# A change to a kernel

A Trainium2 kernel in raw Bass. Each change is traced through the code before it is run; then its result is given, and at the end why.

## The inputs

From the reference program:

~~~python
kernel_name = 'mk_sandwich_d1_jaxref_r2_9a5a61'
~~~

The reference program's inputs, by name, type and shape:

~~~text
L0_attn_x: float32 [2, 4096, 512]
L0_attn_w_qkv: float32 [1536, 512]
L0_attn_w_proj: float32 [512, 512]
L0_attn_b_proj: float32 [512]
L0_ffn_Wq: float32 [512, 512]
L0_ffn_Wk: float32 [512, 512]
L0_ffn_Wv: float32 [512, 512]
L0_ffn_Wqa: float32 [512, 64]
L0_ffn_Wqb: float32 [64, 512]
L0_ffn_Wka: float32 [512, 64]
L0_ffn_Wkb: float32 [64, 512]
L0_ffn_Wg1a: float32 [512, 16]
L0_ffn_Wg1b: float32 [16, 512]
L0_ffn_bg1: float32 [512]
L0_ffn_Wg2a: float32 [512, 16]
L0_ffn_Wg2b: float32 [16, 512]
L0_ffn_bg2: float32 [512]
L0_ffn_We: float32 [512, 4]
L0_ffn_Wga: float32 [512, 64]
L0_ffn_Wgb: float32 [64, 512]
L0_ffn_norm_w: float32 [64]
L0_ffn_Wo: float32 [512, 512]
~~~

## The kernel

This version passes the check below. Parts that the changes do not touch are left out, as marked.

~~~python
import concourse.bass as bass
from concourse import mybir
from contextlib import ExitStack
BATCH, SEQ, C = 2, 4096, 512
P = 128
KT = C // P
TILES = SEQ // P
GT = 4
GROUPS = TILES // GT
ALL = BATCH * TILES
ALL_GROUPS = BATCH * GROUPS
H1, D1 = 16, 32
H2, D2 = 8, 64
PAIRS = H2 // 2
NEXP = 4
# ... lines 16 to 19 left out
HALF = P // 2
# ... lines 21 to 41 left out
def sandwich_kernel(nc, x_d, wqkv_d, wproj_d, bproj_d, wb_d, wl_d, ws_d, wo_d, nw_d, consts_d, out_d):
# ... lines 43 to 52 left out
    with ExitStack() as ctx:
# ... lines 54 to 65 left out
        ident16 = sb("ident16", P, dt=f16)
# ... lines 67 to 102 left out
        qz, xn = cut(C), cut(2, C, dt=f16)
        xnT, qz16 = cut(2, KT, P, dt=f16), cut(2, KT, P, dt=f16)
# ... lines 105 to 112 left out
        q1T, k1T, q2T, k2T = cut(PAIRS, P), cut(PAIRS, P), cut(PAIRS, P), cut(PAIRS, P)
        assert cursor[0] <= REGION, cursor
        am1, am2 = cut(2, PAIRS, P, own=1), cut(2, PAIRS, P, own=1)
        sil, x1 = cut(2, C, own=1), cut(2, C, own=1)
        state0, statex = cut(PAIRS, P, own=1), cut(PAIRS, NEXP * D2, own=1)
        carry0, carryx = cut(PAIRS, P, own=1), cut(PAIRS, NEXP * D2, own=1)
        osum, osq = cut(C, own=1), cut(C, own=1)
# ... lines 120 to 141 left out
        og, og16, ogT = sb("og", C), sb("og16", 2, C, dt=f16), sb("ogT", 2, KT, P, dt=f16)
        junk = sb("junk", C)
        same_c, same_d = sb("same_c", P), sb("same_d", P, dt=f16)
        ones16 = sb("ones16", P, dt=f16)
        centred16, halves16 = sb("centred16", P, dt=f16), sb("halves16", 2, dt=f16)
        lab_i = sb("lab_i", P, dt=f16)
# ... lines 148 to 157 left out
        kmax, ksum, krec, kfac = sb("kmax", H2), sb("ksum", H2), sb("krec", H2), sb("kfac", H2)
        oms, oln, ors = sb("oms", H2), sb("oln", H2), sb("ors", H2)
        psum = ctx.enter_context(nc.psum_tensor("psum", [P, 8, 512], f32))
        bank = [psum[:, i, :] for i in range(8)]
        bank16 = [x.bitcast(f16) for x in bank]
        sems = {}
        def S(name):
            if name not in sems:
                sems[name] = ctx.enter_context(nc.semaphore(name))
# ... lines 167 to 182 stand in the diff
                S(name)
        def cur(n):
            return n + 2
        def prev(n):
            return n + 1
        def loads(n, p):
            return (n - p) * 8 + 16
        def wait_alone(eng, sem, value):
            eng.wait_ge(sem, value)
            eng.nop(nofuse=True)
# ... lines 193 to 196 left out
        def _(sp):
            def load_tile(u, slot):
                sp.dma_start(x4[:, slot, :], x_t[bass.ds(u, 1), :, :].rearrange("a p c -> (a p) c")).then_inc(S(f"x4{slot}_in"), 16)
            def load(j, p):
# ... lines 201 to 213 stand in the diff
            wait_alone(sp, S("xf_ok"), cur(0))
            load_tile(GT, 0)
            with sp.Fori(0, ALL_GROUPS - 2) as g:
                for t in range(1, GT + 1):
                    wait_alone(sp, S("xf_ok"), cur(g * GT + t))
                    load_tile(g * GT + t + GT, t % GT)
            for t in range(1, GT):
                wait_alone(sp, S("xf_ok"), cur((ALL_GROUPS - 2) * GT + t))
                load_tile((ALL_GROUPS - 1) * GT + t, t)
# ... lines 223 to 240 stand in the diff
        def _(pe):
            mm = nc.tensor.matmul
            for name in CREDITS["tensor"]:
                pe.sem_inc(S(name), 1)
            pe.wait_ge(S("setup"), 1)
            def mm3(out, lhs, rhs, start, stop):
                mm(out, lhs(0), rhs(0), start=start, stop=False)
                mm(out, lhs(0), rhs(1), start=False, stop=False)
                return mm(out, lhs(1), rhs(0), start=False, stop=stop)
            def den(n, p, b, ahead=True, back=True):
                pe.wait_ge(S(f"qb{p}_in"), loads(n, p))
                if back:
                    pe.wait_ge(S("sel_ok"), (n - 2) * 4 + 4)
                if ahead:
                    pe.wait_ge(S("carry_ok"), n)
                for g in range(KT):
                    last = mm(bank[0][:, g * P:(g + 1) * P], kden[:, b, g, :], qb[:, p, g, :], start=True, stop=True)
                last.then_inc(S("den_pe"), 1)
            def y_mm(n, b):
                pe.wait_ge(S("qz_ok"), cur(n))
                mm(bank[0], ones16[:, :], bias16[:, :], start=True, stop=False)
# ... lines 262 to 279 stand in the diff
                            lambda x: xnT[:, x, g, :], g == 0, g == KT - 1)
                last.then_inc(S("low_pe"), 1)
            def route(n):
                pe.wait_ge(S("am1_ok"), prev(n))
                for g in range(KT):
                    last = mm3(bank[2][:, 0:NEXP], lambda x: xnT[:, x, g, :], lambda x: wl[:, x, g, 2 * P:],
                               g == 0, g == KT - 1)
# ... lines 287 to 294 stand in the diff
                mm(out, low[:, which, :], ws[:, 0, k, :], start=True, stop=False)
                return mm(out, low[:, which, :], ws[:, 1, k, :], start=False, stop=True)
# ... lines 297 to 303 stand in the diff
            def wide(n, where, w0, done):
                for g in range(KT):
                    last = mm3(bank[where], lambda x: xnT[:, x, g, :], lambda x: wb[:, x, g, w0:w0 + C], g == 0, g == KT - 1)
                last.then_inc(S(done), 1)
            def project_v(n):
                pe.wait_ge(S("carry1_ok"), prev(n))
                wide(n, 1, 2 * C, "v_pe")
            def project_k2(n, back):
                pe.wait_ge(S("carry_ok"), prev(n))
                if back:
# ... lines 314 to 327 left out
            def cumulate(n, back):
# ... lines 329 to 332 left out
                pe.wait_ge(S("same_ok"), cur(n))
                pe.wait_ge(S("hm_ok"), cur(n))
# ... lines 335 to 339 left out
            def half_sums(n):
                pe.wait_ge(S("e1_ok"), cur(n))
                for pr in range(PAIRS):
                    f = slice(pr * P, (pr + 1) * P)
                    for x in range(2):
                        mm(bank[1][:, pr * 10:pr * 10 + 2], ls16[:, x, 0, f], halves16[:, :], start=(x == 0), stop=(x == 1))
                    for x in range(2):
                        last = mm(bank[1][:, pr * 10 + 2:pr * 10 + 10], ls16[:, x, 1, f],
                                  hm[:, :, :].rearrange("p e h -> p (e h)"), start=(x == 0), stop=(x == 1))
                last.then_inc(S("sum_pe"), 1)
            def transposes(n):
                pe.wait_ge(S("sil_ok"), cur(n))
                for src, where, ready in ((q1g, 5, "q1g_ok"), (k1g, 2, "k1g_ok"), (q2g, 4, "q2g_ok"), (k2g, 6, "k2g_ok")):
# ... lines 353 to 355 left out
                    last.then_inc(S("tr_pe"), 1)
            def scores(n, path):
# ... lines 358 to 364 left out
                last.then_inc(S("a_pe"), 1)
            def state_products(n, p, ahead):
                pe.wait_ge(S("vm_ok"), cur(n))
                pe.wait_ge(S("exs_ok"), cur(n))
                for pr in range(PAIRS):
                    for odd in range(2):
                        h = 2 * pr + odd
                        mm(psum[odd * D2:odd * D2 + D2, 1, pr * D2:(pr + 1) * D2],
                           k1g[:, h * D2:(h + 1) * D2], v[:, p, h * D2:(h + 1) * D2], start=True, stop=True)
                pe.wait_ge(S("e2_ok"), cur(n))
                if ahead:
                    pe.wait_ge(S("x1_ok"), cur(n + 1))
                for pr in range(PAIRS):
                    for odd in range(2):
                        h = 2 * pr + odd
                        last = mm(psum[odd * D2:odd * D2 + D2, 3 * (pr // 2), (pr % 2) * 256:(pr % 2) * 256 + 256],
# ... lines 381 to 387 stand in the diff
                pe.wait_ge(S("carry_ok"), cur(n))
                if front:
                    pe.wait_ge(S("ldiff_ok"), cur(n + 1))
                for half in (1, 0):
                    if half == 0 and front:
                        pe.wait_ge(S("v_ok"), cur(n + 1))
                    for r in range(2):
                        for odd in range(2):
                            h = slice(odd * D2, odd * D2 + D2)
# ... lines 397 to 442 stand in the diff
                    project_k(n, back)
                if ahead:
# ... lines 445 to 468 stand in the diff
                pe.wait_ge(S("xn8_ok"), cur(u))
                pe.wait_ge(S("xT4_full"), g * GT + max(t, 1))
                for k in range(KT):
                    for part in range(2):
                        at = (part * KT + k) * P
                        last = nc.tensor.transpose(bank16[t % 2][:, at:at + P],
                                                   xn8[:, p * GT + t, part * C + k * P:part * C + (k + 1) * P], ident16[:, :])
                last.then_inc(S("xT4_pe"), 1)
            def keys(g, p, t):
                u = g * GT + t
                pe.wait_ge(S("xT4_full"), cur(u))
                pe.wait_ge(S("kl_ok"), prev(u))
# ... lines 481 to 483 left out
                last.then_inc(S("k_pe"), 1)
            def queries(g, p, m):
# ... lines 486 to 491 left out
                last.then_inc(S("q_pe"), 1)
# ... lines 493 to 524 left out
            def mixing(b):
# ... lines 526 to 531 left out
                for g in range(KT):
                    mm(bank[MIX_BANKS[b][g]], ctxT[b][:, g, :], wproj[:, g, :], start=True, stop=True).then_inc(S("mix_pe"), 1)
# ... lines 534 to 544 left out
            group(ALL_GROUPS - 1, 1, final=True, ahead=False)
# ... lines 546 to 548 left out
            mixing(0)
            den(0, 0, 0, ahead=False, back=False)
            context(1)
# ... lines 552 to 558 stand in the diff
            with pe.Fori(2, TILES - 2, 2) as n:
                step(n, 0, 0)
                step(n + 1, 1, 0)
# ... lines 562 to 564 left out
            with pe.Fori(TILES, ALL - 2, 2) as n:
                step(n, 0, 1)
                step(n + 1, 1, 1)
            step(ALL - 2, 0, 1)
            step(ALL - 1, 1, 1, ahead=False)
            step(ALL, 0, 1, front=False, ahead=False)
            step(ALL + 1, 1, 1, front=False, back=False, ahead=False)
        @block.scalar
        def _(act):
# ... lines 574 to 578 left out
            for k in range(KT):
                act.wait_ge(S(f"wqk{k}_in"), 16)
                ac(wqk[:, 0, k, :], w_in[:, k, :], ACT.Copy, scale=W_SCALE).then_inc(S("wqk_high"), 1)
# ... lines 582 to 585 left out
                ac(lnv[:, k, :], ss[:, k, :], ACT.Ln, bias=eps[:, :], scale=1.0 / C).then_inc(S(f"lnv{k}_ok"), 1)
                act.wait_ge(S(f"lnv{k}_ok"), n + 1)
                ac(rstd[:, k, :], lnv[:, k, :], ACT.Exp, scale=-0.5).then_inc(S(f"rstd{k}"), 1)
# ... lines 589 to 595 stand in the diff
                ac(xb[:, p, :], xb[:, p, :], ACT.Identity, bias=xmean[:, p, :], scale=-1.0).then_inc(S("xc_ok"), 1)
            def ahead_norm1(n):
                act.wait_ge(S("y_pe"), cur(n))
                rstd_of(n, 0, bank[0], eps_y)
            def ahead_norm2(n, p):
# ... lines 601 to 612 stand in the diff
                ac(xr[:, p, :], x1[:, p, :], ACT.Identity, bias=xmean[:, p, :]).then_inc(S("x1m_ok"), 1)
            def ahead_z(n):
                act.wait_ge(S("den_pe"), cur(n))
                ac(bank[0], bank[0], ACT.Ln, bias=eps_z[:, :]).then_inc(S("zln_ok"), 1)
                act.wait_ge(S("zln_ok"), n + 1)
                ac(bank[0], bank[0], ACT.Exp, scale=-1.0).then_inc(S("z_ok"), 1)
            def front_low(n):
                act.wait_ge(S("low_pe"), cur(n))
                act.wait_ge(S("q2_pe"), prev(n))
                up, down = slice(0, LORA), slice(LORA, P)
# ... lines 623 to 625 left out
                ac(low[down, 3, :], parts[down, 1, :], ACT.Copy, scale=LOW_SCALE).then_inc(S("low1_ok"), 1)
            def front_label(n):
                act.wait_ge(S("lab_ok"), n + 1)
                act.wait_ge(S("rx_pe"), prev(n))
                ac(lab_i[:, :], ident16[:, :], ACT.Copy, scale=lab[:, :]).then_inc(S("labi_ok"), 1)
            def front_router(n):
                act.wait_ge(S("ldiff_ok"), cur(n))
                ac(lexp[:, :], ldiff[:, :], ACT.Exp, scale=1.0 / W_SCALE, accum_out=lsum[:, :]).then_inc(S("lexp_ok"), 1)
            def front_gates(n, part):
                if part == 1:
                    act.wait_ge(S("abs_ok"), cur(n))
                    ac(gch, gch, ACT.Exp, scale=-1.0).then_inc(S("ex_ok"), 1)
                    act.wait_ge(S("ex_ok"), cur(n))
                    ac(gch, gch, ACT.Ln, bias=1.0).then_inc(S("ln_ok"), 1)
                    return
                act.wait_ge(S("g_pe"), cur(n))
                act.wait_ge(S("ls_ok"), prev(n))
                ac(gch, psum[:, 4:7, :].rearrange("p a b -> p (a b)"), ACT.Abs).then_inc(S("abs_ok"), 1)
# ... lines 644 to 649 left out
            def front_v(n, p):
                act.wait_ge(S("v_pe"), cur(n))
                ac(v[:, p, :], bank[1], ACT.Copy, scale=1.0 / W_SCALE).then_inc(S("v_ok"), 1)
# ... lines 653 to 655 left out
            def front_exps(n):
                act.wait_ge(S("cum1_pe"), cur(n))
                act.wait_ge(S("tr_pe"), n * 4 + 1)
                act.wait_ge(S("u_pe"), prev(n))
                ac(ep1, bank[1], ACT.Exp, scale=1.0 / LS_SCALE)
                ac(em1, bank[1], ACT.Exp, scale=-1.0 / LS_SCALE).then_inc(S("e1_ok"), 1)
                act.wait_ge(S("cum_pe"), cur(n))
                ac(ep2, bank[3], ACT.Exp, scale=1.0 / LS_SCALE)
                ac(em2, bank[3], ACT.Exp, scale=-1.0 / LS_SCALE).then_inc(S("e2_ok"), 1)
            def front_exs(n, p):
                act.wait_ge(S("sum_pe"), cur(n))
                act.wait_ge(S("state_ok"), prev(n))
                ac(exs[:, p, :, :, :].rearrange("p a b c -> p (a b c)"), bank[1][:, 0:PAIRS * 10], ACT.Exp,
                   scale=1.0 / LS_SCALE).then_inc(S("exs_ok"), 1)
            def front_transposed(n):
                act.wait_ge(S("inter_pe"), prev(n))
                act.wait_ge(S("a_pe"), n * 2 + 1)
                to_cols(n, q1T, 5, 0, "q1T_ok")
# ... lines 674 to 677 left out
            def back_square(n):
                act.wait_ge(S("osum_ok"), cur(n))
                act.wait_ge(S("oms_ok"), prev(n))
                ac(osq, osum, ACT.Square).then_inc(S("osq_ok"), 1)
            def back_rms(n):
# ... lines 683 to 693 stand in the diff
            def step(n, p, front=True, back=True, tail=True, ahead=True):
                m, t = n - 1, n - 2
                if front:
# ... lines 697 to 736 stand in the diff
                act.wait_ge(S("xlnv_ok"), u + 1)
                ac(rstd1[:, :], lnv1[:, :], ACT.Exp, scale=-0.5).then_inc(S("xrstd_ok"), 1)
            def full4(g, p, t):
                act.wait_ge(S("xT4_pe"), cur(g * GT + t))
                ac(xT4[:, p, :, :, t * P:(t + 1) * P].rearrange("p x k c -> p (x k) c"),
                   bank16[t % 2].rearrange("p (k c) -> p k c", k=2 * KT), ACT.Copy).then_inc(S("xT4_full"), 1)
            def key_high(u):
                act.wait_ge(S("k_pe"), cur(u))
                act.wait_ge(S("moment_pe"), prev(u))
                act.wait_ge(S("kacc_ok"), prev(u))
                ac(k16[:, 0, :], bank[2], ACT.Relu).then_inc(S("kh_ok"), 1)
            def query(g, m):
                if m == 0:
                    act.wait_ge(S("q4_out"), g * (16 * GT) + 1)
                act.wait_ge(S("q_pe"), g * KT + m + 2)
                ac(q4[:, :, m, :], bank[3].rearrange("p (t c) -> p t c", t=GT), ACT.Relu,
                   scale=1.0 / W_SCALE).then_inc(S("q_read"), 1)
            def high(u, slot, moments_before=None):
                act.wait_ge(S("xf_ok"), cur(u))
                if moments_before is not None:
                    act.wait_ge(S("moment_pe"), prev(moments_before))
                ac(xn8[:, slot, 0:C], xf, ACT.Copy).then_inc(S("xh_ok"), 1)
            def store_q(g):
                wait_alone(act, S("q_read"), g * KT + KT + 1)
                for t in range(GT):
                    act.dma_start(q_g[bass.ds(g, 1), t, :, :].rearrange("a p c -> (a p) c"),
                                  q4[:, t, :, :].rearrange("p a b -> p (a b)")).then_inc(S("q4_out"), 16)
# ... lines 764 to 777 left out
            def keep_moments(b):
                act.wait_ge(S("moment_pe"), cur(b * TILES + TILES - 1))
# ... lines 780 to 783 left out
            def mixed(b):
                act.wait_ge(S("ctx_ok"), (6, 8)[b])
                for g in range(KT):
                    act.wait_ge(S("mix_pe"), b * KT + g + 1)
                    ac(mix_f[:, b, g, :], bank[MIX_BANKS[b][g]], ACT.Copy, scale=rk[:, b, g:g + 1]).then_inc(S("mix_f_ok"), 1)
# ... lines 789 to 799 left out
                group(g + 1, 1)
            group(ALL_GROUPS - 2, 0, more=False)
            group(ALL_GROUPS - 1, 1, ahead=False, more=False)
# ... lines 803 to 813 stand in the diff
                step(n, 0)
                step(n + 1, 1)
            step(ALL - 2, 0)
            step(ALL - 1, 1, ahead=False)
            step(ALL, 0, front=False, ahead=False)
            step(ALL + 1, 1, front=False, back=False, ahead=False)
            for p in range(2):
                wait_alone(act, S("out_ok"), cur(ALL - 2 + p))
                act.dma_start(out_p[bass.ds(ALL // 2 - 1, 1), p, :, :].rearrange("a p c -> (a p) c"),
                               ob[:, p, :]).then_inc(S(f"out{p}"), 16)
        @block.gpsimd
        def _(pool):
# ... lines 826 to 893 left out
            def add_keys(u, b):
                pool.wait_ge(S("kl_ok"), cur(u))
                pool.wait_ge(S("kacc_ok"), prev(u))
                nc.gpsimd.tensor_tensor(kacc[b], kacc[b], k16, ALU.add).then_inc(S("kacc_ok"), 1)
            def back_am(n):
                pool.wait_ge(S("am2_ok"), cur(n))
                pool.wait_ge(S("am1_ok"), cur(n))
                nc.gpsimd.tensor_tensor(am1[:, :, :, :], am1[:, :, :, :], am2[:, :, :, :], ALU.add).then_inc(S("am_ok"), 1)
            def front_vm(n, p):
                pool.wait_ge(S("v_ok"), cur(n))
                pool.wait_ge(S("hm_ok"), cur(n))
                wait_alone(pool, S("u_pe"), prev(n))
                for e in range(NEXP):
                    last = nc.gpsimd.tensor_scalar(vm[:, e, :], v[:, p, :], m4[:, p, e:e + 1], 1.0, ALU.mult, ALU.mult)
                last.then_inc(S("vm_ok"), 1)
            def front_k2(n):
                pool.wait_ge(S("kfac_ok"), n + 1)
                nc.gpsimd.tensor_tensor(kd.rearrange("p (h d) -> p h d", h=H2), kd.rearrange("p (h d) -> p h d", h=H2),
                                        kfac[:, :].unsqueeze(2).to_broadcast([P, H2, D2]), ALU.mult).then_inc(S("kr_ok"), 1)
                pool.wait_ge(S("e2_ok"), cur(n))
                pool.wait_ge(S("kr_ok"), cur(n))
                nc.gpsimd.tensor_tensor(k2g, kd, em2, ALU.mult).then_inc(S("k2g_ok"), 1)
            def front_state(n):
                pool.wait_ge(S("decay_ok"), n + 1)
                pool.wait_ge(S("inter_pe"), prev(n))
                pool.wait_ge(S("carry_ok"), prev(n))
                pool.wait_ge(S("vm_ok"), cur(n))
                nc.gpsimd.tensor_tensor(state0, carry0, decay[:, :, 0].unsqueeze(2).to_broadcast([P, PAIRS, P]), ALU.mult)
# ... lines 922 to 927 stand in the diff
                if front:
# ... lines 929 to 934 stand in the diff
                high, low_part = (mix[1][:, x].rearrange("p a b -> p (a b)") for x in range(2))
                then_step(nc.gpsimd.tensor_scalar(src, src, W_SCALE, 1.0, ALU.mult, ALU.mult))
                then_step(nc.gpsimd.tensor_scalar(high, src, 1.0, 1.0, ALU.mult, ALU.mult))
                nc.gpsimd.tensor_tensor(low_part, src, high, ALU.subtract).then_inc(S("mix1_ok"), 2)
# ... lines 939 to 942 left out
            for t in range(ALL):
# ... lines 944 to 959 left out
        def _(dve):
# ... lines 961 to 981 left out
            def heads(ap):
                return ap.rearrange("p (h d) -> p h d", h=H2)
            def wide(ap, n):
                return ap.unsqueeze(2).to_broadcast([ap.shape[0], ap.shape[1], n])
            def split(n, dst, src, high, done):
                ve.tensor_copy(dst[:, 0], src).then_inc(S(high), 1)
                dve.wait_ge(S(high), n + 1)
                ve.tensor_tensor(dst[:, 1], src, dst[:, 0], ALU.subtract).then_inc(S(done), 1)
            def ahead_residual(n, p, again=True):
                if again:
                    dve.wait_ge(S("x1m_ok"), n)
                dve.wait_ge(S("rstd0"), n + 1)
                dve.wait_ge(S("xc_ok"), cur(n))
                ve.scalar_tensor_tensor(x1[:, p, :], bank[0], rstd[:, 0, :], xb[:, p, :], ALU.mult, ALU.subtract).then_inc(S("x1_ok"), 1)
            def ahead_low(n, p):
                dve.wait_ge(S("xnh_ok"), cur(n))
                ve.scalar_tensor_tensor(xn[:, 1], x1[:, p, :], rstd[:, 1, :], xn[:, 0], ALU.mult, ALU.subtract).then_inc(S("xn_ok"), 1)
# ... lines 999 to 1023 left out
            def back_carry(n, reset):
                if reset:
                    ve.memset(carryx, 0.0).then_inc(S("carry_ok"), 1)
                    return
                for half in range(2):
                    last = ve.tensor_tensor(carryx[:, 2 * half:2 * half + 2, :], bank[3 * half].rearrange("p (r c) -> p r c", r=2),
                                            statex[:, 2 * half:2 * half + 2, :], ALU.add)
                last.then_inc(S("carry_ok"), 1)
# ... lines 1032 to 1045 left out
            def front_low(n):
# ... lines 1047 to 1054 left out
                ve.scalar_tensor_tensor(low[up, 3, :], parts[down, 1, :], LOW_SCALE, low[down, 3, :], *minus).then_inc(S("low_ok"), 1)
            def front_router(n):
# ... lines 1057 to 1061 left out
                ve.tensor_scalar(ldiff[:, :], logits, lmax[:, :], None, ALU.subtract).then_inc(S("ldiff_ok"), 1)
            def front_label(n):
                dve.wait_ge(S("lscore_ok"), n + 1)
                ve.reduce_max(lab[:, :], lscore[:, :], X).then_inc(S("lab_ok"), 1)
            def front_onehot(n, p):
                dve.wait_ge(S("lab_ok"), n + 1)
                dve.wait_ge(S("vm_ok"), prev(n))
                ve.tensor_scalar(m4[:, p, :], score, lab[:, :], None, ALU.is_equal).then_inc(S("m4_ok"), 1)
                dve.wait_ge(S("m4_ok"), n + 1)
                dve.wait_ge(S("sum_pe"), prev(n))
                ve.tensor_tensor(hm[:, :, :], wide(m4[:, p, :], 2), halves.unsqueeze(1).to_broadcast([P, NEXP, 2]), ALU.mult).then_inc(S("hm_ok"), 1)
            def front_prob(n):
                dve.wait_ge(S("lexp_ok"), cur(n))
                ve.reciprocal(rr[:, :], lsum[:, :]).then_inc(S("rr_ok"), 1)
                dve.wait_ge(S("rr_ok"), n + 1)
                ve.tensor_scalar(rq[:, :], rr[:, :], D2 ** -0.5, None, ALU.mult).then_inc(S("rq_ok"), 1)
# ... lines 1078 to 1084 stand in the diff
                dve.wait_ge(S("ln_ok"), cur(n))
                dve.wait_ge(S("sum_pe"), prev(n))
# ... lines 1087 to 1094 stand in the diff
                ve.scalar_tensor_tensor(flat(ls16[:, 1]), flat(logsig[:, 0:2, :]), LS_SCALE, flat(ls16[:, 0]),
                                        ALU.mult, ALU.subtract).then_inc(S("lsl_ok"), 1)
            def front_kmax(n):
                dve.wait_ge(S("k2_pe"), cur(n))
                ve.reduce_max(kmax[:, :], heads(bank[3]), X).then_inc(S("kmax_ok"), 1)
            def front_kdiff(n):
                dve.wait_ge(S("kmax_ok"), n + 1)
                dve.wait_ge(S("kr_ok"), prev(n))
                dve.wait_ge(S("k2g_ok"), prev(n))
                ve.tensor_tensor(heads(kd), heads(bank[3]), wide(kmax[:, :], D2), ALU.subtract).then_inc(S("kd_ok"), 1)
            def front_kfac(n):
                dve.wait_ge(S("ke_ok"), cur(n))
                ve.reduce_sum(ksum[:, :], heads(kd), X).then_inc(S("ksum_ok"), 1)
                dve.wait_ge(S("ksum_ok"), n + 1)
                ve.reciprocal(krec[:, :], ksum[:, :]).then_inc(S("krec_ok"), 1)
                dve.wait_ge(S("krec_ok"), n + 1)
                ve.tensor_scalar(kfac[:, :], krec[:, :], rr[:, :], None, ALU.mult).then_inc(S("kfac_ok"), 1)
            def front_gated_1(n):
                dve.wait_ge(S("e1_ok"), cur(n))
                dve.wait_ge(S("q1_pe"), cur(n))
                ve.scalar_tensor_tensor(q1g, bank[5], D2 ** -0.5 / W_SCALE, ep1, ALU.mult, ALU.mult).then_inc(S("q1g_ok"), 1)
# ... lines 1116 to 1121 left out
            def front_decay(n, p):
                dve.wait_ge(S("exs_ok"), cur(n))
                dve.wait_ge(S("state_ok"), prev(n))
                ve.tensor_tensor(decay[:, :, :], exs[:, 1 - p, :, :, 1], exs[:, p, :, :, 0], ALU.mult).then_inc(S("decay_ok"), 1)
            def ahead_qz(n, p, b):
                dve.wait_ge(S("z_ok"), cur(n))
# ... lines 1128 to 1131 left out
            def ahead_qz_split(n):
                dve.wait_ge(S("qzf_ok"), n + 1)
                dve.wait_ge(S("y_pe"), prev(n))
                split(n, qz16.rearrange("p x a b -> p x (a b)"), qz[:, :], "qzh_ok", "qz_ok")
# ... lines 1136 to 1152 stand in the diff
                dve.wait_ge(S("x1m_ok"), cur(n))
                ve.scalar_tensor_tensor(ob[:, p, :], bank[7], rstd[:, 2, :], xr[:, p, :], ALU.mult, ALU.add).then_inc(S("out_ok"), 1)
            def step(n, p, b, front=True, back=True, tail=True, ahead=True, reset=False):
                m, mp, t = n - 1, 1 - p, n - 2
                if back:
                    back_masks(m)
                    back_carry1(m, reset)
# ... lines 1160 to 1170 stand in the diff
                    back_select(m, mp)
                if front:
                    front_prob(n)
                    front_logsig(n)
                if back:
                    back_join(m)
                if front:
# ... lines 1178 to 1205 stand in the diff
                ve.bn_stats(st1[:, :], x4[:, t, :]).then_inc(S("xst_ok"), 1)
                wait_alone(dve, S("xst_ok"), u + 1)
                ve.bn_aggr(mv1[:, :], st1[:, :]).then_inc(S("xmv_ok"), 1)
            def tile_normed(g, p, t):
                u = g * GT + t
                dve.wait_ge(S("xrstd_ok"), u + 1)
                ve.tensor_scalar(xf, x4[:, t, :], mv1[:, 0:1], rstd1[:, :], ALU.subtract, ALU.mult).then_inc(S("xf_ok"), 1)
                dve.wait_ge(S("xf_ok"), cur(u))
                dve.wait_ge(S("xh_ok"), cur(u))
                ve.tensor_tensor(xn8[:, p * GT + t, C:2 * C], xf, xn8[:, p * GT + t, 0:C], ALU.subtract).then_inc(S("xn8_ok"), 1)
            def key_low(u):
                dve.wait_ge(S("kh_ok"), cur(u))
                ve.scalar_tensor_tensor(k16[:, 1, :], bank[2], 0.0, k16[:, 0, :], ALU.max, ALU.subtract).then_inc(S("kl_ok"), 1)
# ... lines 1219 to 1228 left out
            def keep_moments(b):
                dve.wait_ge(S("moment_pe"), cur(b * TILES + TILES - 1))
# ... lines 1231 to 1298 left out
def layouts(i):
# ... lines 1300 to 1303 left out
    by_row = np.arange(C).reshape(2, 2, 2, D2).transpose(0, 2, 1, 3).reshape(C)
# ... lines 1305 to 1313 left out
        for rows in range(0, ROW_ONE, 2 * GLR):
# ... lines 1315 to 1356 left out
~~~

## The check

Each version is built for the chip and then run in the instruction-level simulator with its race detector on. The run must end, and the outputs must be finite and agree with the reference within bounds. A version can fail by a data race, a semaphore race, a deadlock, NaN or inf, wrong values, a read of memory that it has not written, or a refusal by the build. The simulator fills memory that was never written with NaN and refuses most reads of bytes that still belong to an earlier tile. The race detector takes semaphore waits and drains, with what follows from them, as order. Queue order serves between TensorE's matmuls and transposes, except in the row-tile case below; on another engine it does not order a compute instruction's write after an earlier compute instruction's read, whatever the distance. It also counts as data races, when nothing orders them, two engines on one PSUM bank and 32-partition quadrant, reads included; two matmuls from different row tiles of one tiling mode into one bank and quadrant; and two Pool instructions in which different Q7 cores both read or both write the same 16 partitions, the cores being counted from each operand's start partition. A wait on an engine's compute instruction covers its earlier compute instructions. Most reads of SBUF or PSUM bytes last written under another tensor's name are refused, padding included.

## Change 1, to the kernel above

~~~diff
--- before.py
+++ after.py
@@ -167,16 +167,16 @@
             return sems[name]
         CREDITS = {
             "scalar": ["xT4_full", "kh_ok", "q_read", "xh_ok",
-                       "xnT_ok", "low1_ok", "labi_ok", "lexp_ok", "abs_ok", "ex_ok", "ln_ok", "sig_ok",
+                       "low1_ok", "labi_ok", "lexp_ok", "abs_ok", "ex_ok", "ln_ok", "sig_ok",
                        "v_ok", "ke_ok", "e1_ok", "e2_ok", "exs_ok", "q1T_ok", "k1T_ok", "q2T_ok", "k2T_ok",
-                       "osq_ok", "ogT_ok", "z_ok", "xc_ok", "xnh_ok", "x1m_ok"],
+                       "osq_ok", "z_ok", "ogh_ok", "xc_ok", "xnh_ok", "x1m_ok"],
             "vector": ["xn8_ok", "xf_ok", "kl_ok", "low_ok", "x1_ok", "xn_ok", "am1_ok", "am2_ok", "carry1_ok", "carry_ok", "ldiff_ok",
                        "same_ok", "osum_ok", "ls_ok", "lsl_ok", "sil_ok", "kd_ok", "k1g_ok", "q1g_ok", "q2g_ok",
-                       "qz_ok", "on_ok", "og_ok", "out_ok", "hm_ok"],
-            "tensor": ["xT4_pe", "q_pe", "k_pe", "moment_pe", "y_pe", "tr_pe", "a_pe", "t_pe", "u_pe", "low_pe",
+                       "qz_ok", "out_ok", "hm_ok"],
+            "tensor": ["xT4_pe", "q_pe", "k_pe", "moment_pe", "y_pe", "tr_pe", "a_pe", "u_pe", "low_pe",
                        "ix_pe", "inter_pe", "rx_pe", "route_pe", "g_pe", "o_pe", "k2_pe", "q1_pe", "q2_pe", "cum1_pe", "cum_pe", "sum_pe",
-                       "den_pe", "og_pe", "wo_pe", "v_pe"],
-            "gpsimd": ["kacc_ok", "am_ok", "vm_ok", "kr_ok", "k2g_ok", "state_ok"],
+                       "den_pe", "wo_pe", "v_pe"],
+            "gpsimd": ["kacc_ok", "am_ok", "vm_ok", "kr_ok", "k2g_ok", "state_ok", "on_ok", "ogf_ok", "og_ok"],
         }
         for names in CREDITS.values():
             for name in names:
@@ -201,13 +201,22 @@
                 sp.dma_start(xb[:, p, :], x_p[bass.ds(j, 1), p, :, :].rearrange("a p c -> (a p) c")).then_inc(S(f"xb{p}_in"), 16)
                 sp.dma_start(qb[:, p, :, :].rearrange("p a b -> p (a b)"),
                              q_p[bass.ds(j, 1), p, :, :].rearrange("a p c -> (a p) c")).then_inc(S(f"qb{p}_in"), 16)
+            def turn_xn(n):
+                wait_alone(sp, S("q1_pe"), prev(n))
+                wait_alone(sp, S("xn_ok"), cur(n))
+                sp.dma_start_transpose(xnT.rearrange("p x a b -> p (x a) b"), xn.rearrange("p x c -> p (x c)")).then_inc(S("xnT_in"), 16)
+            def turn_og(n):
+                wait_alone(sp, S("wo_pe"), prev(n))
+                wait_alone(sp, S("og_ok"), cur(n))
+                sp.dma_start_transpose(ogT[:, :, :, :].rearrange("p x a b -> p (x a) b"),
+                                       og16[:, :, :].rearrange("p x c -> p (x c)")).then_inc(S("ogT_in"), 16)
             def store(j, p):
                 wait_alone(sp, S("out_ok"), cur(j * 2 + p))
                 sp.dma_start(out_p[bass.ds(j, 1), p, :, :].rearrange("a p c -> (a p) c"), ob[:, p, :]).then_inc(S(f"out{p}"), 16)
             sp.dma_start(cst[:, :], consts_d).then_inc(S("consts_in"), 16)
             for k in range(KT):
                 sp.dma_start(w_in[:, k, :], wqkv_d[:, k, 0:2 * C]).then_inc(S(f"wqk{k}_in"), 16)
-            for name in ("q4_out", "out0", "out1"):
+            for name in ("q4_out", "out0", "out1", "ogT_in", "xnT_in"):
                 sp.sem_inc(S(name), 1)
             for t in range(GT):
                 load_tile(t, t)
@@ -223,18 +232,27 @@
             wait_alone(sp, S("q4_out"), 16 * GT * ALL_GROUPS + 1)
             for p in range(2):
                 load(0, p)
+            turn_xn(0)
             for p in range(2):
                 wait_alone(sp, S("x1_ok"), 2 + p)
                 wait_alone(sp, S("qz_ok"), 2 + p)
                 load(1, p)
+                turn_xn(1 + p)
+            turn_og(0)
             with sp.Fori(2, ALL // 2) as j:
                 for p in range(2):
                     wait_alone(sp, S("x1_ok"), j * 2 + p)
                     wait_alone(sp, S("qz_ok"), j * 2 + p)
                     load(j, p)
                     store(j - 2, p)
-            for p in range(2):
-                store(ALL // 2 - 2, p)
+                    turn_xn(j * 2 + p - 1)
+                    turn_og(j * 2 + p - 3)
+            store(ALL // 2 - 2, 0)
+            turn_xn(ALL - 1)
+            turn_og(ALL - 3)
+            store(ALL // 2 - 2, 1)
+            turn_og(ALL - 2)
+            turn_og(ALL - 1)
             for p in range(2):
                 wait_alone(sp, S(f"out{p}"), BATCH * (TILES // 2 * 16) + 1)
         @block.tensor
@@ -262,18 +280,11 @@
                 for g in range(KT):
                     last = mm3(bank[0], lambda x: qz16[:, x, g, :], lambda x: mix[b][:, x, g, :], False, g == KT - 1)
                 last.then_inc(S("y_pe"), 1)
-            def xn_transpose(n, again):
-                pe.wait_ge(S("xn_ok"), cur(n))
+            def low_rank(n, again):
+                pe.wait_ge(S("xnT_in"), n * 16 + 17)
                 if again:
                     pe.wait_ge(S("osum_ok"), n)
                     pe.wait_ge(S("out_ok"), n - 1)
-                for g in range(KT):
-                    for part in range(2):
-                        at = (part * KT + g) * P
-                        last = nc.tensor.transpose(bank16[7][:, at:at + P], xn[:, part, g * P:(g + 1) * P], ident16[:, :])
-                last.then_inc(S("t_pe"), 1)
-            def low_rank(n):
-                pe.wait_ge(S("xnT_ok"), cur(n))
                 for part in range(2):
                     for g in range(KT):
                         last = mm3(bank[7][:, part * P:(part + 1) * P], lambda x: wl[:, x, g, part * P:(part + 1) * P],
@@ -287,8 +298,8 @@
                 last.then_inc(S("route_pe"), 1)
             def label_bc(n):
                 pe.wait_ge(S("labi_ok"), cur(n))
-                pe.wait_ge(S("low_ok"), cur(n))
-                mm(bank[7][:, 2 * P:3 * P], ones16[:, :], lab_i[:, :], start=True, stop=True).then_inc(S("rx_pe"), 1)
+                pe.wait_ge(S("am2_ok"), prev(n))
+                mm(bank[6][:, 0:P], ones16[:, :], lab_i[:, :], start=True, stop=True).then_inc(S("rx_pe"), 1)
             def second(out, which, k):
                 if which == 1:
                     return mm(out, low[:, 1, :], ws[:, 0, k, :], start=True, stop=True)
@@ -297,7 +308,7 @@
             def gates(n):
                 pe.wait_ge(S("low_ok"), cur(n))
                 pe.wait_ge(S("am1_ok"), prev(n))
-                pe.wait_ge(S("am2_ok"), prev(n))
+                pe.wait_ge(S("same_ok"), cur(n))
                 for k, which in ((0, 1), (1, 1), (2, 0)):
                     last = second(bank[4 + k], which, k)
                 last.then_inc(S("g_pe"), 1)
@@ -381,7 +392,7 @@
                                   k2g[:, h * D2:(h + 1) * D2], vm[:, :, h * D2:(h + 1) * D2], start=True, stop=True)
                 last.then_inc(S("u_pe"), 1)
             by_row = bank[7].rearrange("p (f o r d) -> p f o r d", f=2, o=2, r=2)
-            def inter(n, front):
+            def inter_sparse(n, front):
                 pe.wait_ge(S("state_ok"), cur(n))
                 pe.wait_ge(S("q2T_ok"), cur(n))
                 pe.wait_ge(S("am1_ok"), cur(n))
@@ -397,46 +408,44 @@
                             last = mm(psum[:, 2 * half + odd, r * 256:r * 256 + 256], q2T[h, 2 * half + r, :],
                                       statex[h, 2 * half + r, :], start=True, stop=True)
                 last.then_inc(S("ix_pe"), 1)
+            def inter_dense(n, front):
                 if not front:
                     pe.wait_ge(S("out_ok"), n)
-                if front:
-                    pe.wait_ge(S("same_ok"), cur(n + 1))
                 for pr in range(PAIRS):
-                    last = mm(by_row[:, pr // 2, :, pr % 2, :], q1T[:, pr, :], state0[:, pr, :].rearrange("p (o d) -> p o d", o=2),
-                              start=(pr == 0), stop=False, skip_group_check=True)
+                    for rows in (slice(0, HALF), slice(HALF, P)):
+                        last = mm(by_row[rows, pr // 2, :, pr % 2, :], q1T[:, pr, rows],
+                                  state0[:, pr, :].rearrange("p (o d) -> p o d", o=2),
+                                  start=(pr == 0), stop=False, skip_group_check=True)
                 last.then_inc(S("inter_pe"), 1)
             def intra(n, p):
                 pe.wait_ge(S("am_ok"), cur(n))
                 for pr in range(PAIRS):
                     for odd in range(2):
                         h = 2 * pr + odd
-                        last = mm(by_row[:, pr // 2, odd, pr % 2, :], am1[:, odd, pr, :], v[:, p, h * D2:(h + 1) * D2],
-                                  start=False, stop=True, skip_group_check=True)
+                        for rows in (slice(0, HALF), slice(HALF, P)):
+                            last = mm(by_row[rows, pr // 2, odd, pr % 2, :], am1[:, odd, pr, rows], v[:, p, h * D2:(h + 1) * D2],
+                                      start=False, stop=True, skip_group_check=True)
                 last.then_inc(S("o_pe"), 1)
-            def og_transpose(n, back):
-                pe.wait_ge(S("og_ok"), cur(n))
+            def out_mm(n, back):
+                pe.wait_ge(S("ogT_in"), n * 16 + 17)
                 if back:
                     pe.wait_ge(S("osum_ok"), cur(n + 1))
-                for g in range(KT):
-                    for part in range(2):
-                        at = (part * KT + g) * P
-                        last = nc.tensor.transpose(bank16[7][:, at:at + P], og16[:, part, g * P:(g + 1) * P], ident16[:, :])
-                last.then_inc(S("og_pe"), 1)
-            def out_mm(n):
-                pe.wait_ge(S("ogT_ok"), cur(n))
                 for g in range(KT):
                     last = mm3(bank[7], lambda x: ogT[:, x, g, :], lambda x: wo[:, x, g, :], g == 0, g == KT - 1)
                 last.then_inc(S("wo_pe"), 1)
             def step(n, p, b, front=True, back=True, tail=True, ahead=True):
                 m, mp, t = n - 1, 1 - p, n - 2
                 if front:
-                    low_rank(n)
+                    low_rank(n, tail)
                     route(n)
                     project_v(n)
+                    label_bc(n)
+                if back:
+                    inter_sparse(m, front)
+                if front:
                     gates(n)
-                    label_bc(n)
-                if back:
-                    inter(m, front)
+                if back:
+                    inter_dense(m, front)
                     intra(m, mp)
                 if front:
                     project_k2(n, back)
@@ -445,24 +454,19 @@
                     den(n + 1, mp, b, back=back)
                 if front:
                     project_q1(n)
-                if tail:
-                    og_transpose(t, back)
                 if front:
                     project_q2(n)
                     cumulate(n, back)
-                if tail:
-                    out_mm(t)
-                if front:
-                    half_sums(n)
                 if ahead:
                     y_mm(n + 1, b)
+                if front:
+                    half_sums(n)
+                if tail:
+                    out_mm(t, back)
                 if front:
                     transposes(n)
                     state_products(n, p, ahead)
                     scores(n, 0)
-                if ahead:
-                    xn_transpose(n + 1, back)
-                if front:
                     scores(n, 1)
             def transpose4(g, p, t):
                 u = g * GT + t
@@ -552,7 +556,6 @@
             pe.wait_ge(S("mix_ok"), 2)
             y_mm(0, 0)
             mixing(1)
-            xn_transpose(0, again=False)
             pe.wait_ge(S("mix_f_ok"), 2 * KT)
             step(0, 0, 0, back=False, tail=False)
             step(1, 1, 0, tail=False)
@@ -589,7 +592,9 @@
             def to_cols(n, dst, where, k, done):
                 act.wait_ge(S("tr_pe"), n * 4 + 2 + k)
                 ac(dst.rearrange("p a b -> p (a b)"), bank[where], ACT.Copy).then_inc(S(done), 1)
-            def ahead_centre(n, p):
+            def ahead_centre(n, p, again=True):
+                if again:
+                    act.wait_ge(S("x1m_ok"), n)
                 act.wait_ge(S(f"xb{p}_in"), loads(n, p))
                 ac(junk[:, :], xb[:, p, :], ACT.Copy, scale=1.0 / C, accum_out=xmean[:, p, :]).then_inc(S("xmean_ok"), 1)
                 act.wait_ge(S("xmean_ok"), n + 1)
@@ -601,12 +606,8 @@
                 act.wait_ge(S("x1_ok"), cur(n))
                 rstd_of(n, 1, x1[:, p, :], zero_eps)
                 act.wait_ge(S("rstd1"), n + 1)
-                act.wait_ge(S("t_pe"), prev(n))
+                act.wait_ge(S("xnT_in"), n * 16 + 1)
                 ac(xn[:, 0], x1[:, p, :], ACT.Copy, scale=rstd[:, 1, :]).then_inc(S("xnh_ok"), 1)
-            def ahead_full(n, p):
-                act.wait_ge(S("t_pe"), cur(n))
-                act.wait_ge(S("q1_pe"), prev(n))
-                ac(xnT.rearrange("p x a b -> p (x a b)"), bank16[7], ACT.Copy).then_inc(S("xnT_ok"), 1)
             def front_residual(n, p, again):
                 if again:
                     act.wait_ge(S("out_ok"), n)
@@ -683,11 +684,12 @@
                 act.wait_ge(S("oms_ok"), n + 2)
                 ac(oln[:, :], oms[:, :], ACT.Ln, bias=zero_eps[:, :], scale=1.0 / D2).then_inc(S("oln_ok"), 1)
                 act.wait_ge(S("oln_ok"), n + 1)
+                act.wait_ge(S("on_ok"), prev(n))
                 ac(ors[:, :], oln[:, :], ACT.Exp, scale=-0.5).then_inc(S("ors_ok"), 1)
-            def back_og(n):
-                act.wait_ge(S("og_pe"), cur(n))
-                act.wait_ge(S("wo_pe"), prev(n))
-                ac(ogT[:, :, :, :].rearrange("p x a b -> p (x a b)"), bank16[7], ACT.Copy).then_inc(S("ogT_ok"), 1)
+            def back_og_high(n):
+                act.wait_ge(S("ogf_ok"), cur(n))
+                act.wait_ge(S("ogT_in"), n * 16 + 1)
+                ac(og16[:, 0, :], og[:, :], ACT.Copy).then_inc(S("ogh_ok"), 1)
             def back_norm3(n):
                 act.wait_ge(S("wo_pe"), cur(n))
                 rstd_of(n, 2, bank[7], eps_scaled)
@@ -697,40 +699,38 @@
                     front_low(n)
                     front_label(n)
                     front_v(n, p)
+                if ahead:
+                    ahead_centre(n + 1, 1 - p)
+                if front:
                     front_gates(n, 0)
                     front_router(n)
                     front_gates(n, 1)
                     front_sig_high(n)
+                if ahead:
+                    ahead_z(n + 1)
                 if back:
                     back_square(m)
                 if front:
                     front_ke(n)
                     front_sig(n)
+                    front_exps(n)
+                if back:
+                    back_rms(m)
                 if ahead:
-                    ahead_z(n + 1)
-                if tail:
-                    back_og(t)
-                if front:
-                    front_exps(n)
-                if back:
-                    back_rms(m)
+                    ahead_norm1(n + 1)
+                if front:
+                    front_exs(n, p)
+                if ahead:
+                    ahead_norm2(n + 1, 1 - p)
                 if tail:
                     back_norm3(t)
                 if front:
-                    front_exs(n, p)
-                if ahead:
-                    ahead_centre(n + 1, 1 - p)
-                    ahead_norm1(n + 1)
-                if front:
                     front_transposed(n)
-                if ahead:
-                    ahead_norm2(n + 1, 1 - p)
-                if front:
                     front_transposed2(n)
-                if ahead:
-                    ahead_full(n + 1, 1 - p)
                 if front:
                     front_residual(n, p, tail)
+                if back:
+                    back_og_high(m)
             def norm_tile(u):
                 act.wait_ge(S("xmv_ok"), u + 1)
                 ac(lnv1[:, :], mv1[:, 1:2], ACT.Ln, bias=zero_eps[:, :]).then_inc(S("xlnv_ok"), 1)
@@ -803,11 +803,10 @@
             keep_moments(1)
             mixed(0)
             ahead_z(0)
-            ahead_centre(0, 0)
+            ahead_centre(0, 0, again=False)
             ahead_norm1(0)
             mixed(1)
             ahead_norm2(0, 0)
-            ahead_full(0, 0)
             step(0, 0, back=False, tail=False)
             step(1, 1, tail=False)
             with act.Fori(2, ALL - 2, 2) as n:
@@ -922,6 +921,18 @@
                 nc.gpsimd.tensor_tensor(statex.rearrange("p a (e d) -> p a e d", e=NEXP), carryx.rearrange("p a (e d) -> p a e d", e=NEXP),
                                         decay[:, :, 1:PATHS].unsqueeze(3).to_broadcast([P, PAIRS, NEXP, D2]),
                                         ALU.mult).then_inc(S("state_ok"), 1)
+            def back_gated(n, p):
+                pool.wait_ge(S("ors_ok"), n + 1)
+                pool.wait_ge(S("ogh_ok"), prev(n))
+                nc.gpsimd.tensor_tensor(og[:, :].rearrange("p (h d) -> p h d", h=H2), osum.rearrange("p (h d) -> p h d", h=H2),
+                                        ors[:, :].unsqueeze(2).to_broadcast([P, H2, D2]), ALU.mult).then_inc(S("on_ok"), 1)
+                pool.wait_ge(S("on_ok"), cur(n))
+                pool.wait_ge(S("sil_ok"), cur(n))
+                nc.gpsimd.tensor_tensor(og[:, :], og[:, :], sil[:, p, :], ALU.mult).then_inc(S("ogf_ok"), 1)
+            def back_og_low(n):
+                pool.wait_ge(S("ogf_ok"), cur(n))
+                pool.wait_ge(S("ogh_ok"), cur(n))
+                nc.gpsimd.tensor_tensor(og16[:, 1, :], og[:, :], og16[:, 0, :], ALU.subtract).then_inc(S("og_ok"), 1)
             def step(n, p, front=True, back=True):
                 if back:
                     back_am(n - 1)
@@ -929,6 +940,9 @@
                     front_vm(n, p)
                     front_k2(n)
                     front_state(n)
+                if back:
+                    back_gated(n - 1, 1 - p)
+                    back_og_low(n - 1)
             def mix_late():
                 pool.wait_ge(S("mix_f_ok"), 2 * KT)
                 src = mix_f[:, 1, :, :].rearrange("p a b -> p (a b)")
@@ -1078,7 +1092,7 @@
             def front_masks(n):
                 dve.wait_ge(S("rx_pe"), cur(n))
                 dve.wait_ge(S("cum_pe"), prev(n))
-                row = bank[7][:, 2 * P:3 * P]
+                row = bank[6][:, 0:P]
                 ve.scalar_tensor_tensor(same_d[:, :], row, lab[:, :], centred, ALU.is_equal, ALU.mult)
                 ve.scalar_tensor_tensor(same_c[:, :], row, lab[:, :], causal, ALU.is_equal, ALU.mult).then_inc(S("same_ok"), 1)
             def front_logsig(n):
@@ -1087,8 +1101,10 @@
                 dve.wait_ge(S("sil_ok"), prev(n))
                 ve.scalar_tensor_tensor(flat(logsig), psum[:, 4:7, :].rearrange("p a b -> p (a b)"), 0.0, gch,
                                         ALU.min, ALU.subtract).then_inc(S("ls_ok"), 1)
-            def front_sil(n, p):
+            def front_sil(n, p, again):
                 dve.wait_ge(S("sig_ok"), cur(n))
+                if again:
+                    dve.wait_ge(S("ogf_ok"), n)
                 ve.tensor_tensor(sil[:, p, :], bank[6], logsig[:, 2, :], ALU.mult).then_inc(S("sil_ok"), 1)
             def front_lslow(n):
                 dve.wait_ge(S("lsh_ok"), n + 1)
@@ -1136,17 +1152,6 @@
             def back_norm(n):
                 dve.wait_ge(S("osq_ok"), cur(n))
                 ve.reduce_sum(oms[:, :], heads(osq), X).then_inc(S("oms_ok"), 1)
-            def back_normed(n):
-                dve.wait_ge(S("ors_ok"), n + 1)
-                dve.wait_ge(S("og_ok"), prev(n))
-                ve.tensor_tensor(heads(og[:, :]), heads(osum), wide(ors[:, :], D2), ALU.mult).then_inc(S("on_ok"), 1)
-            def back_gated(n, p):
-                dve.wait_ge(S("on_ok"), cur(n))
-                ve.tensor_tensor(og[:, :], og[:, :], sil[:, p, :], ALU.mult).then_inc(S("ogf_ok"), 1)
-            def back_split(n):
-                dve.wait_ge(S("ogf_ok"), n + 1)
-                dve.wait_ge(S("og_pe"), prev(n))
-                split(n, og16[:, :, :], og[:, :], "ogh_ok", "og_ok")
             def back_out(n, p):
                 dve.wait_ge(S(f"out{p}"), (n - p) * 8 + 1)
                 dve.wait_ge(S("rstd2"), n + 1)
@@ -1160,11 +1165,11 @@
                     back_masks2(m)
                 if front:
                     front_router(n)
+                    front_label(n)
+                if back:
+                    back_carry(m, reset)
+                if front:
                     front_low(n)
-                    front_label(n)
-                if back:
-                    back_carry(m, reset)
-                if front:
                     front_onehot(n, p)
                     front_masks(n)
                 if back:
@@ -1178,28 +1183,25 @@
                     front_kmax(n)
                     front_kdiff(n)
                     front_lslow(n)
-                    front_kfac(n)
-                    front_sil(n, p)
-                if back:
-                    back_norm(m)
                 if ahead:
                     ahead_qz(n + 1, mp, b)
                     ahead_qz_split(n + 1)
                 if front:
+                    front_kfac(n)
+                    front_sil(n, p, tail)
+                if back:
+                    back_norm(m)
+                if front:
                     front_gated_1(n)
                     front_gated_q2(n)
-                if back:
-                    back_normed(m)
-                    back_gated(m, mp)
+                if ahead:
+                    ahead_residual(n + 1, mp)
+                if front:
+                    front_decay(n, p)
+                if ahead:
+                    ahead_low(n + 1, mp)
                 if tail:
                     back_out(t, p)
-                if front:
-                    front_decay(n, p)
-                if back:
-                    back_split(m)
-                if ahead:
-                    ahead_residual(n + 1, mp)
-                    ahead_low(n + 1, mp)
             def tile_stats(g, t):
                 u = g * GT + t
                 dve.wait_ge(S(f"x4{t}_in"), g * 16 + 16)
~~~

### Trace

1. The hunks, in order.
 - CREDITS: drops `xnT_ok`, `ogT_ok`, `t_pe`, `og_pe`; moves `on_ok`, `og_ok` to gpsimd; adds `ogf_ok`, `ogh_ok`.
 - SP: `turn_xn` and `turn_og` DMA transposes, with `xnT_in`, `ogT_in` starting at 1; new trip order.
 - PE: both TensorE transposes go; `low_rank` waits on `xnT_in`; `label_bc` moves from bank 7 to bank 6; `gates` waits on `same_ok`; `inter` splits in two; dense and intra matmuls go by 64 output rows; step order changes.
 - ACT: `ahead_centre` and `ahead_z` earlier; `back_og_high` writes `og16[:, 0, :]`; `ahead_full` and `back_og` go.
 - Pool: `back_gated` and `back_og_low` arrive.
 - DVE: the `og` work leaves; `front_sil` waits on `ogf_ok`; reordered.

2. DMA counts. `xnT_in` is 1 at the start and 16(n+1)+1 after `turn_xn(n)`. `low_rank(0)` waits 17, n=2 waits 49, n=63 waits 1025: each is the full count. Could two transposes share the semaphore in flight? `xn_ok(n)` needs `xnh_ok(n)`, and ACT first waits `xnT_in >= n*16+1`, so the earlier one has landed. For `ogT_in`, `wo_pe prev(n)` follows `out_mm(n-1)`, which waited for the full count. The Trainium skill's DMA page says only the full 16 means landed, and that transposing streams on different queues corrupt each other; both transposes here are issued from SP, one stream.

3. Transpose operands. `xn` flattens to [128,1024] f16 and `xnT` to [128,8,128]; block `part*KT+g` matches the old `at`. Destination is SBUF, 2-byte, 128 partitions: legal. The same holds for `og16` and `ogT`.

4. `xnT` overwrite. `turn_xn(n)` waits `q1_pe prev(n)`, yet `project_q2(n-1)` follows q1. Is it exposed? `xn_ok(n)` comes from `x1_ok(n)`, from `y_pe(n)`, and `y_mm(n)` stands after `project_q2` and `cumulate` in PE step n-1. Covered. For n=0, ACT passes `mixed(1)`, hence all of `mix_pe`, before `xnh_ok`, so earlier PE readers of the shared region are done.

5. SP order against the steps. At u=4 SP does load 4, store 0, `turn_xn(3)`, `turn_og(1)`. Out(0) arises in step 2 after `out_mm(0)`, whose `turn_og(0)` was issued earlier; xn(3) and og(1) are also made in step 2; their consumers are in step 3. At general u all products are of step u-2 and consumers in step u-1. At the end, store 60, `turn_xn(63)`, `turn_og(61)`, store 61, `turn_og(62)`, `turn_og(63)` follow the same order. No cycle from SP.

6. Banks 6 and 7. `label_bc(n)` writes bank 6 after `am2_ok prev(n)`; `route(n)` already waited `am1_ok prev(n)`. `gates` waits `same_ok cur(n)`, so DVE's read of the row is finished before bank 6 is rewritten. Bank 7: `low_rank(n)` waits `osum_ok >= n` (osum n-2) and `out_ok >= n-1` (out n-3), its last readers. `inter_dense` follows `gates`, which waited `low_ok`. `out_mm(t)` waits `osum_ok` for m. At step 64, `inter_dense(63)` waits `out_ok >= 63`, so out(61) is done. All closed.

7. Half-row matmuls. Outputs start at partitions 0 and 64, K is 128, so they are different column tiles of one row range. `start=(pr == 0)` clears bits once per pair of quadrants, as the PSUM page's zero region states; later columns overwrite clear bits and intra then adds. Values stay.

8. Engine waits in step n. PE goes `label_bc`, `inter_sparse`, `gates`; DVE gives `lab` and `carry_ok` before `front_low` and `front_masks`; ACT gives labi and v before the gates. `y_mm(n+1)` needs `qz_ok`, which DVE emits after `front_lslow`; ACT's `ahead_z` comes after `front_sig_high`. ACT `front_exps` precedes `half_sums`; norm1, exs, norm2 meet y_pe, sum_pe, x1_ok in order. DVE's residual, decay, low, out match. `front_sil(n)` needs ogf(n-2), in Pool step n-1. No cycle.

9. Pool writes. Could `on(n)` overwrite `og` while `back_og_low(n-1)` reads it? Its `ors_ok` wait descends from osum, `o_pe` and `am_ok(n)`, a Pool instruction later than `back_og_low(n-1)`. Closed. ACT's read of `og` is held by `ogh_ok prev(n)`. `og16` is protected against the DMA by `ogT_in >= n*16+1`. `sil[:, p, :]` is rewritten only through `ogf_ok >= n`. `ors` is guarded by `on_ok prev(n)`.

10. `osum` is now read by Pool, while DVE rewrites it. `back_join(n)` follows `o_pe(n)`, hence `am_ok(n)`, after Pool's `on(n-1)`. If the unprinted `back_select` also writes `osum`, mid-run steps are covered: `inter_sparse` waits `v_ok cur(n+1)`, an ACT instruction after `back_og_high(n-1)`, which waited `ogf_ok`. At step 64, with `front=False`, that chain is absent, and `state_ok(63)` precedes `on(62)` on Pool. The body of `back_select` is left out, including any `on_ok` wait, so the printed lines show no race.

11. `ahead_centre` earlier overwrites `xmean` and `junk`; `x1m_ok >= n` covers the residual that read `xmean`. Its load comes from SP trip u=n+1, whose prerequisites belong to step n-2 or before.

12. Weighing: nothing certain fails. The riskiest new access is Pool's read of `osum`, closed for `back_join` by `am_ok` through `o_pe`; the residual doubt is a race at the last step in unprinted lines. The forecast is a pass.

Verdict before the run: it passes the check (chance of passing: 66 in 100).

### Result

The version failed with a data race.

~~~text
PsumBankConflict: PSUM bank conflict (core 0): PE WRITE(psum) and the earlier DVE READ(psum) both use PSUM bank 7, partitions 0-31, and nothing orders them: the earlier instruction is DVE instruction #3483 and engine PE is only synchronized with DVE instructions through #3482.
Prior Instruction I-8436 : DVE TensorScalarPtr wait:S[x1m_ok]>=64 out=[dt.float32@region2_set+11792:[[13056, 128], [1, 512]]] in=[dt.float32@psum_set+3584:[[4096, 128], [1, 512]], dt.float32@rstd_set+2:[[3, 128], [1, 1]], dt.float32@region2_set+8192:[[13056, 128], [1, 512]]] op0=AluOpType.mult reverse0=False op1=AluOpType.add reverse1=False apply_transpose=False is_tensor_scalar_addr=False is_scalar_tensor_tensor=True is_tensor_tensor_scan=False negate_second_output=False  update:S[out_ok]++1
Current Instruction I-4751 :  PE Matmult wait:S[ogT_in]>=1025 out=[dt.float32@psum_set+3584:[[4096, 128], [1, 512]]] in=[dt.float16@wo_set:[[4096, 128], [1, 512]], dt.float16@ogT_set:[[1024, 128], [1, 128]]] start_tensor_calc=True stop_tensor_calc=False tile_size=(128, 128) tile_position=(0, 0) 
~~~

## Trying a fix

The message pits the later PE matmul, waiting `ogT_in` >= 1025, against the earlier DVE read, waiting `x1m_ok` >= 64. Since 63*16+17 is 1025 and `cur(62)` is 64, these are `out_mm(63)` in step 65 and `back_out(62)` in step 64, on bank 7. `out_mm` waits `osum_ok` only under `if back:`, and step 65 has `back=False`. `osum_ok` for 63 would not serve anyway: `back_join(63)` precedes `back_out(62)` on DVE. Before the change `og_ok` for 63 came from DVE's `back_split(63)`, queued behind `back_out(62)`; moving it to Pool set the fault off. Step 6 overlooked this call. The repair must supply `out_ok` after `back_out(62)`: credit 1 plus 63 increments, 64, or `n + 1`. Other `out_mm` calls have `back=True`, whose `osum_ok` follows the previous `back_out`.

~~~diff
--- before.py
+++ after.py
@@ -431,4 +431,6 @@
                 if back:
                     pe.wait_ge(S("osum_ok"), cur(n + 1))
+                else:
+                    pe.wait_ge(S("out_ok"), n + 1)
                 for g in range(KT):
                     last = mm3(bank[7], lambda x: ogT[:, x, g, :], lambda x: wo[:, x, g, :], g == 0, g == KT - 1)
~~~

The new wait runs once, for n=63, and passes at 64, after `back_out(62)` has read bank 7. That read itself follows `rstd2` from `back_norm3(62)`, so ACT's read is covered too. No cycle arises: `back_out(62)` needs `out_mm(62)` from step 64, and the next `out_ok` increment needs `out_mm(63)`. The failing pair stands almost at the end of the run, so few accesses remain to hide another fault; wrong values are the residual risk. Chance of passing: 88 in 100.

The patched version passed the check.

The run confirms the cause and the epilogue wait; the patched version was not run on a chip. The patch cures the fault and takes back no part of the change. Only `out_mm(63)` gains a wait. It gives up the chance for that matmul to start before `back_out(62)` ends, an overlap that bank 7 cannot allow. Waiting `out_ok` for `n + 1` in every `out_mm` call would be another place to mend; no run tested it.

## Why change 1 failed

The deciding rule comes from the check and the Trainium skill's PSUM page: two engines on one PSUM bank and quadrant need an order, reads included. Here the two also touch the same bytes, so a matmul that ran wholly before the read would leave `back_out(62)` with values of tile 63. A real overlap on a chip would raise `PSUM_COLLISION` and could give wrong data. Whether the long route through ACT, Pool and DMA leaves an overlap in practice was not run.

The trace in hindsight. Step 6 went wrong: "`out_mm(t)` waits `osum_ok` for m." It took the wait as unconditional, although the code puts it under `if back:`. Of the epilogue it examined only step 64, for `inter_dense(63)`, so its "All closed" was false. Step 12 rested on this: its "nothing certain fails" and its forecast were wrong, and it placed the residual doubt in unprinted lines while the fault stood in printed ones.

Following `ogT_in` back through Pool and ACT to `oms_ok` of `back_norm(63)`, and reading the new DVE order with `back_norm(m)` before `back_out(t)`, would have shown the read uncovered. Step 1 recorded that "the `og` work leaves" DVE, but no step listed the ordering lost with it.

Step 8's "No cycle" concerned only deadlock and could not settle this. The doubt in step 10 about `osum` at step 64 was another pair; the patched version leaves those lines alone, and the check did not object there.

To carry over. When a producer moves to another engine, list what its old semaphore also covered on the old queue, and recheck each conditional wait in every call where its flag is false, the epilogue's included.
